# Turning the per-row maxima with a TensorE transpose through the shared PSUM slots, with fewer shift DMAs and a matching scheduler job

A Trainium2 kernel in raw Bass, reviewed for correctness before it was run.

## The reference

~~~python
import numpy as np
import jax
import jax.numpy as jnp
def _softmax(x, axis=-1):
    return jax.nn.softmax(x, axis=axis)
def _gelu(x):
    return jax.nn.gelu(x, approximate=True)
def _silu(x):
    return jax.nn.silu(x)
def _sigmoid(x):
    return jax.nn.sigmoid(x)
def _layernorm(x, axis=-1, eps=1e-05):
    m = jnp.mean(x, axis=axis, keepdims=True)
    v = jnp.var(x, axis=axis, keepdims=True)
    return (x - m) / jnp.sqrt(v + eps)
def _scatter_add(tgt, idx, src, axis=0):
    return tgt.at[idx].add(src)
def _segment_sum(src, seg, n):
    return jax.ops.segment_sum(src, seg, n)
kernel_name = 'mk_prb_d1_jaxref_r4_c800f6'
def setup_inputs(seed: int=0):
    np.random.seed(seed)
    _w = jnp.asarray
    def _L0_attn_setup():
        import jax, jax.numpy as jnp
        import numpy as np
        B, S, D = (2, 512, 256)
        N_HEADS, N_KV_HEADS = (16, 4)
        HEAD_DIM = D // N_HEADS
        KV_GROUPS = N_HEADS // N_KV_HEADS
        ROPE_BASE = 10000.0
        def _apply_rope(t, cos, sin):
            t1, t2 = jnp.split(t, 2, axis=-1)
            return jnp.concatenate([t1 * cos - t2 * sin, t1 * sin + t2 * cos], axis=-1)
        key = jax.random.key(seed)
        ks = jax.random.split(key, 5)
        s = 0.02
        return {'x': jax.random.normal(ks[0], (B, S, D), dtype=jnp.float32), 'wq': jax.random.normal(ks[1], (D, D), dtype=jnp.float32) * s, 'wk': jax.random.normal(ks[2], (D, N_KV_HEADS * HEAD_DIM), dtype=jnp.float32) * s, 'wv': jax.random.normal(ks[3], (D, N_KV_HEADS * HEAD_DIM), dtype=jnp.float32) * s, 'wo': jax.random.normal(ks[4], (D, D), dtype=jnp.float32) * s}
    _L0_attn_in = _L0_attn_setup()
    def _L0_ffn_setup():
        import jax, jax.numpy as jnp
        import numpy as np
        B, N, D = (4, 512, 256)
        SPARSITY = 0.01
        key = jax.random.key(seed)
        k1, k2, k3 = jax.random.split(key, 3)
        x = jax.random.normal(k1, (B, N, D), dtype=jnp.float32)
        spatial = jax.random.normal(k2, (D, D), dtype=jnp.float32) * 0.02
        freq = jnp.fft.fft(spatial, axis=-1)
        k = int(D * SPARSITY)
        mag = jnp.abs(freq)
        kth = jax.lax.top_k(mag, k)[0][:, -1:]
        w_sparse = jnp.where(mag >= kth, freq, 0.0 + 0j)
        bias = jax.random.normal(k3, (D,), dtype=jnp.float32) * 0.01
        return {'x': x, 'w_freq_real': jnp.real(w_sparse).astype(jnp.float32), 'w_freq_imag': jnp.imag(w_sparse).astype(jnp.float32), 'bias': bias}
    _L0_ffn_in = _L0_ffn_setup()
    _d = {'L0_attn_x': _L0_attn_in['x'], 'L0_attn_wq': _L0_attn_in['wq'], 'L0_attn_wk': _L0_attn_in['wk'], 'L0_attn_wv': _L0_attn_in['wv'], 'L0_attn_wo': _L0_attn_in['wo'], 'L0_ffn_w_freq_real': _L0_ffn_in['w_freq_real'], 'L0_ffn_w_freq_imag': _L0_ffn_in['w_freq_imag'], 'L0_ffn_bias': _L0_ffn_in['bias']}
    _x0 = _d['L0_attn_x']
    _d['L0_attn_x'] = jax.random.normal(jax.random.fold_in(jax.random.key(seed), 1), (2, 2048, 256), dtype=_x0.dtype)
    del _x0
    return _d
def reference(L0_attn_x, L0_attn_wq, L0_attn_wk, L0_attn_wv, L0_attn_wo, L0_ffn_w_freq_real, L0_ffn_w_freq_imag, L0_ffn_bias):
    def _L0_attn_ref(x, wq, wk, wv, wo):
        import jax, jax.numpy as jnp
        import numpy as np
        B, S, D = (2, 512, 256)
        N_HEADS, N_KV_HEADS = (16, 4)
        HEAD_DIM = D // N_HEADS
        KV_GROUPS = N_HEADS // N_KV_HEADS
        ROPE_BASE = 10000.0
        def _apply_rope(t, cos, sin):
            t1, t2 = jnp.split(t, 2, axis=-1)
            return jnp.concatenate([t1 * cos - t2 * sin, t1 * sin + t2 * cos], axis=-1)
        Bx, Sx, Dx = x.shape
        q = (x @ wq).reshape(Bx, Sx, N_HEADS, HEAD_DIM)
        k = (x @ wk).reshape(Bx, Sx, N_KV_HEADS, HEAD_DIM)
        v = (x @ wv).reshape(Bx, Sx, N_KV_HEADS, HEAD_DIM)
        half = HEAD_DIM // 2
        inv_freq = 1.0 / ROPE_BASE ** (jnp.arange(0, half, dtype=jnp.float32) / half)
        pos = jnp.arange(Sx, dtype=jnp.float32)
        ang = pos[:, None] * inv_freq[None, :]
        cos = jnp.cos(ang)[:, None, :]
        sin = jnp.sin(ang)[:, None, :]
        q = _apply_rope(q, cos, sin)
        k = _apply_rope(k, cos, sin)
        k = jnp.broadcast_to(k[:, :, None, :, :], (Bx, Sx, KV_GROUPS, N_KV_HEADS, HEAD_DIM)).reshape(Bx, Sx, N_HEADS, HEAD_DIM)
        v = jnp.broadcast_to(v[:, :, None, :, :], (Bx, Sx, KV_GROUPS, N_KV_HEADS, HEAD_DIM)).reshape(Bx, Sx, N_HEADS, HEAD_DIM)
        scale = 1.0 / jnp.sqrt(jnp.float32(HEAD_DIM))
        scores = jnp.einsum('bshd,bthd->bhst', q, k) * scale
        causal = jnp.tril(jnp.ones((Sx, Sx), dtype=bool))
        scores = jnp.where(causal[None, None, :, :], scores, jnp.float32(-jnp.inf))
        attn = jax.nn.softmax(scores, axis=-1)
        out = jnp.einsum('bhst,bthd->bshd', attn, v).reshape(Bx, Sx, Dx)
        return out @ wo
    def _L0_ffn_ref(x, w_freq_real, w_freq_imag, bias):
        import jax, jax.numpy as jnp
        import numpy as np
        B, N, D = (4, 512, 256)
        SPARSITY = 0.01
        w = jax.lax.complex(w_freq_real, w_freq_imag)
        x_freq = jnp.fft.fft(x, axis=-1)
        y_freq = jnp.einsum('bnd,do->bno', x_freq, w)
        y = jnp.real(jnp.fft.ifft(y_freq, axis=-1))
        return y + bias
    x = L0_attn_x
    xn = _layernorm(x, axis=-1)
    x = x + _L0_attn_ref(xn, L0_attn_wq, L0_attn_wk, L0_attn_wv, L0_attn_wo) + _L0_ffn_ref(xn, L0_ffn_w_freq_real, L0_ffn_w_freq_imag, L0_ffn_bias)
    return x
_drawn_inputs = setup_inputs
def setup_inputs(seed=0):
    import zlib
    import numpy as np
    out = dict(_drawn_inputs(seed))
    spreads = {}
    factors = {'L0_attn_wq': 8.0,
     'L0_attn_wk': 8.0,
     'L0_attn_wv': 8.0,
     'L0_attn_wo': 8.0,
     'L0_ffn_bias': 27.383}
    for name, (base, spread) in spreads.items():
        noise = np.random.default_rng([zlib.crc32(name.encode()), seed]).standard_normal(out[name].shape)
        drawn = base * np.exp(spread * noise) if base else spread * noise
        out[name] = jnp.asarray(drawn.astype(out[name].dtype))
    for name, factor in factors.items():
        out[name] = (out[name] * factor).astype(out[name].dtype)
    return out
~~~

## The kernel before

This version passed the check below.

Parts that the change does not touch are left out, as marked.

~~~python
import concourse.bass as bass
from concourse import mybir
from contextlib import ExitStack
def attention_fourier_block(nc, x, wq, wk, wv, wo, w_re, w_im, bias, dft, rope, out):
    fp32 = mybir.dt.float32
    bf16 = mybir.dt.bfloat16
    f32r = mybir.dt.float32r
    ALU = mybir.AluOpType
    ACT = mybir.ActivationFunctionType
    AX = mybir.AxisListType
    P = 128
    NB, SEQ, D = x.shape
    KV = 4
    HD = wk.shape[1] // KV
    NH = D // HD
    R = NH // KV
    N8 = HD // 2
    KD = KV * HD
    KC = D // P
    CH = 512
    CT = CH // P
    NJ = SEQ // CH
    CHUNKS = NB * NJ
    STEPS = CHUNKS * KV
    BTILES = SEQ // P
    ROWS = 3 * HD
    FULL = ROWS + 2
    HALF = 64
    KS = NJ + 1
    RING = 3
    STATS_AT = 1
    BESIDE = [4, 8, 12, 16] + [20, 24, 28, 32] + [36, 40, 44, 48] + [52, 56, 60, 62] + [66, 70, 74, 78] + [82, 86, 90, 94] + [96, 98, 100, 102] + [106] * 4
    STAGE_FIRST = (16, 17, 18, 19, 20)
    LAG = 2
    DEEP = 3
    VW = 32
    NEG = -1.0e30
    WARM = 44
    EPS = 1e-5
    QC0, KC0, VC0 = 0, D, D + P
    WCOLS = D + P + KD
    BY_HALF = (0, 2, 1, 3)
    USES = (4, 4, 2, 2)
    PART_ROWS = (0, 0, 1)
    KEY_ROWS = (0, 1, 0)
    x_v = x.rearrange("b (t p) d -> p (b t) d", p=P)
    out_v = out.rearrange("b (t p) d -> p (b t) d", p=P)
    scratch = nc.dram_tensor("parts_scratch", [CHUNKS, 2, D + KD, CH], fp32, kind="Internal").ap()
# ... lines 49 to 64 left out
    UNITS = [units(n // KV % NJ) for n in range(STEPS)]
    BEGIN = [0]
    for n in range(STEPS):
        BEGIN.append(BEGIN[-1] + len(UNITS[n]))
    TOTAL = BEGIN[STEPS]
# ... lines 70 to 74 left out
    A_USES, LAST_OF = [], []
# ... lines 76 to 78 left out
    OPENING = [("rope", 0, 0), ("rope", 1, 0), ("t", 0, 0), ("t", 0, 1), ("qk", 0), ("qk", 1), ("qk", 2)]
    OPENING += [("rope", m, k) for m in range(2) for k in range(1, NJ)]
    OPENING += [("v", 0), ("t", 1, 0), ("t", 1, 1), ("qk", 3)]
    def schedule():
# ... lines 83 to 93 left out
        aside_at, beside, asked = 0.0, 0, 0
        started, loads, waiting_x, norms = {3}, [], [], set()
        stage = [("qk", 4), ("v", 1), ("qk", 5)]
        stage += [("t", cc, c) if kind == "t" else (("qk", 3 * cc + c) if kind == "qk" else ("v", cc))
                 for cc in range(2, CHUNKS) for kind, c in (("t", 0), ("t", 1), ("qk", 0), ("qk", 1), ("qk", 2), ("v", 0))]
        back = [("e", cc, h) if kind == "e" else (("e2", cc, h) if kind == "e2" else ("e3", cc, h, i))
                for cc in range(CHUNKS) for h in range(2) for kind, i in (("e", 0), ("e2", 0), ("e3", 0), ("e3", 1))]
        normed = {}
        on_at = {}
        pooled = {}
        big = 1.0e9
        def add_pool(ready, rank, job):
            nonlocal asked
            asked += 1
            pool_jobs.append((ready, rank, asked, job))
        def run_pool(until):
            nonlocal pool_free
            while pool_jobs:
                at = max(pool_free, min(e[0] for e in pool_jobs))
                if at > until:
                    return
# ... lines 115 to 126 left out
                elif job[0] == "r":
# ... lines 128 to 135 left out
                    else:
                        parts_at[m] = pool_free
                        if m + 1 in qc_at and m + 1 not in started:
                            started.add(m + 1)
                            add_pool(max(pool_free, qc_at[m + 1]), 1.0, ("r", m + 1, 0))
                        issue_dma(pool_free, ("store", m))
                elif job[0] == "add":
                    _, cc, h, i = job
                    adds[cc, h, i] = pool_free
                    if i == 1:
                        issue_dma(pool_free, ("out", cc, h))
        def issue_dma(ready, job):
            nonlocal sp_free, dma_free
            start = max(sp_free, ready + 0.1)
            count = {"shift": 8, "store": 4, "kload": 6, "qload": 6, "out": 1, "x": 1}[job[0]]
            size = {"shift": 0.01, "store": 0.5, "kload": 0.8, "qload": 1.5, "out": 0.25, "x": 0.5}[job[0]]
            sp_free = start + count * (0.62 if job[0] in ("shift", "store") else 0.45)
            dma.append(job)
            if job[0] == "shift":
                shifted[job[1]] = sp_free + 2.3
                return
            dma_free = max(dma_free, start + 0.5) + size / 0.2
            landed = max(dma_free, sp_free) + 2.0
            if job[0] == "store":
                stored[job[1]] = landed
                m = job[1]
# ... lines 162 to 164 left out
            elif job[0] == "out":
                outs[job[1], job[2]] = landed
                if job[2] == 1 and job[1] + NJ < CHUNKS:
                    waiting_x.append((landed, job[1] + NJ))
            elif job[0] == "x":
                x_at[job[1]] = landed
            elif job[0] == "qload":
                q_ready[job[1]] = landed
        def run_dma():
# ... lines 174 to 191 left out
            for cc in range(2, CHUNKS):
                if cc not in norms and cc - 1 in xnT_at and cc in x_at and x_at[cc] <= now:
                    norms.add(cc)
                    add_pool(max(xnT_at[cc - 1], x_at[cc]), 1.5, ("n", cc))
        def full(kind, took, ready):
            nonlocal now, mode
            start = max(now, half[0], half[1], ready) + (0.15 if mode == "half" else 0.0)
            half[0] = half[1] = start + took
            now, mode = start + took - 0.1, kind
            return start + took + 0.12
        def rows(h, took, ready):
            nonlocal now, mode
            start = max(now, half[h], ready)
# ... lines 205 to 209 left out
            return start + took + 0.12
        def on_act(end, took, ready=0.0):
            nonlocal act
            act = max(act, end + 0.07, ready) + took
            return act
        def on_dve(end, took):
            nonlocal dve
            dve = max(dve, end + 0.07) + took
            return dve
        def bank_ready():
            return ring[len(ring) - RING] if len(ring) >= RING else 0.0
        def slot_ready():
            return slots[len(slots) - 2] if len(slots) >= 2 else 0.0
        def take(job, done):
# ... lines 224 to 271 left out
        def back_ready():
# ... lines 273 to 280 left out
            return max(on_at.get((cc, h), big), bank_ready())
        def do_b():
            nonlocal next_b
            g, k = next_b
# ... lines 285 to 298 left out
        def do_a():
# ... lines 300 to 304 left out
            per = len(heads) // 2
            end = rows(a_part, per * max(0.19, w * 0.00046) + (0.08 if diag else 0.0), a_ready())
            pe.append(("a", len(slots), a_part))
            if a_part == 1:
                a_part = 0
                return
            a_part = 1
            next_a += 1
            seq_a.append(use)
            slots.append(on_dve(end, 0.154 + 0.001042 * 2 * per * w) + 0.1)
            if use == LAST_OF[n]:
                dve += 0.95
                issue_dma(dve, ("shift", n))
                if n == STATS_AT:
                    dve += 6.5
        def do_v():
            nonlocal next_v
            g = next_v
            n, u = where(g)
            w = CH - UNITS[n][u][1]
            end = full("values", 2 * max(0.1, w * 0.00088), v_ready())
            pe.append(("pv", g))
            pv_at.append(end)
            next_v += 1
            if u == len(UNITS[n]) - 1:
                copied.append(on_act(end, 0.53))
        def do_stage():
            job = stage.pop(0)
            took = {"t": 0.45, "qk": 1.75, "v": 1.0}[job[0]]
# ... lines 334 to 349 left out
            else:
                take(job, on_act(end, 0.32))
        def do_back():
            job = back[0]
            ready = back_ready()
# ... lines 355 to 376 left out
        while next_v < TOTAL or back:
            run_pool(now)
            run_dma()
            ready = {"a": a_ready(), "b": b_ready(), "v": v_ready(), "s": stage_ready(), "e": back_ready()}
            soon = now + 0.05
            choice = None
            step = min(where(min(next_b[0], TOTAL - 1))[0], STEPS - 1)
            first_s = step in STAGE_FIRST and ready["s"] <= soon
            aside = "s" if first_s else ("e" if ready["e"] <= soon else ("s" if ready["s"] <= soon else None))
            if aside and beside >= BESIDE[step] and min(ready["a"], ready["b"], ready["v"]) < big:
                aside = None
            if a_part == 0:
                choice = "a" if not (ready["b"] <= soon and pe[-1][0] != "b") else "b"
            elif aside and pe and pe[-1][0] == "pv" and now - aside_at > 2.5 and act - now > 0.5:
                choice = aside
            elif ready["a"] <= soon and dve - now < 1.4:
                choice = "a"
            elif ready["b"] <= soon and act - now < 1.2:
                choice = "b"
            elif ready["v"] <= soon:
                choice = "v"
            elif aside:
                choice = aside
            elif ready["a"] <= soon:
                choice = "a"
            elif ready["b"] <= soon:
                choice = "b"
            else:
                first = min(ready.values())
                assert first < big, (ready, next_b, next_v, next_a, stage[:1], back[:1])
                choice = min(("a", "b", "v"), key=lambda k: ready[k])
                if ready[choice] > first + 1.0 and (beside < BESIDE[step] or ready[choice] == big):
                    choice = min(ready, key=lambda k: ready[k])
            if choice in ("s", "e"):
                aside_at = now
                beside += 1
            {"a": do_a, "b": do_b, "v": do_v, "s": do_stage, "e": do_back}[choice]()
        now += 1000.0
        run_pool(now)
        return pe, pool, dma, bank, seq_a
    PE_ORDER, POOL_ORDER, DMA_ORDER, BANK, SEQ_A = schedule()
    for k, job in enumerate(OPENING):
        BANK[job] = k
    LAST_USE = [SEQ_A.index(use) for use in LAST_OF]
    ROOTS_JOB = ("b", BEGIN[STATS_AT + 2], 0)
    ROOTS_BACK = next(job[1] for job in PE_ORDER[PE_ORDER.index(ROOTS_JOB):] if job[0] == "a") + 2
    ACT_ORDER, waiting = [], []
    for job in PE_ORDER:
        if job[0] == "pv":
            n, u = where(job[1])
            if u == 0:
                ACT_ORDER += waiting
                waiting = []
            if u == len(UNITS[n]) - 1:
                waiting.append(("sums", n))
        elif job[0] == "e":
            ACT_ORDER += waiting
            waiting = []
        elif job[0] != "a":
            ACT_ORDER.append(job)
            if job[0] == "b":
                ACT_ORDER += waiting
                waiting = []
    ACT_ORDER += waiting
    def back_job(e):
        return SEQ_A.index(("e", e // 2, e % 2))
    def last_bank(g):
        n, u = where(g)
        return BANK["s", g, UNITS[n][u][2] - 1]
    def diag_of(g):
        n, u = where(g)
        return UNITS[n][u][3]
    ctx = ExitStack()
    with ctx:
        def sb(name, shape, dt):
            return ctx.enter_context(nc.sbuf_tensor(name, shape, dt))
        def pb(name, shape, dt):
            return ctx.enter_context(nc.psum_tensor(name, shape, dt))
        def sem(name):
            return ctx.enter_context(nc.semaphore(name))
# ... lines 457 to 492 left out
        stat = sb("stat", [P, CHUNKS * CT, 2], fp32)
        var = sb("var", [P, CHUNKS * CT], fp32)
        std = sb("std", [P, CHUNKS * CT], fp32)
        rstd = sb("rstd", [P, CHUNKS * CT], fp32)
        tmp = sb("tmp", [P, CHUNKS * CT], fp32)
        tmp2 = sb("tmp2", [P, CHUNKS * CT], fp32)
        pmax = sb("pmax", [P, R, CT, NJ], fp32)
        smax = sb("smax", [P, R * CT], fp32)
        spart = sb("spart", [P, 2, 2, R * CT // 2], f32r)
        spartT = sb("spartT", [P, 2, 2 * R * CT], fp32)
        rl = sb("rl", [P, 2, NH], fp32)
        psA = pb("psA", [P, 4, 512], fp32)
        psS = pb("psS", [P, RING, 512], fp32)
        psO = pb("psO", [P, 512], fp32)
        S = {name: sem(name) for name in (
            "wqk_in", "wv_in", "rope_in", "rest_in", "dft_in", "bias_in", "wo_in", "x_two_in",
            "ident_ready", "const_ready", "ones_ready", "rep_ready", "rest_ready", "negated", "w_ready", "dft_first", "t_copied", "dft_second", "m_copied",
            "bn_ready", "stat_ready", "var_ready", "std_ready", "newton",
            "xn_first", "xn_ready", "bias_added",
            "first_turn", "first_sum", "first_parts", "turn_done", "parts_done", "stored_0", "stored_1",
            "q_first_in", "q_in_0", "q_in_1", "k_in_0", "k_in_1",
            "bank_full", "bank_free", "a_full", "a_free", "pv_done", "o_copied", "diag_masked",
            "smax_ready", "spart_ready", "spartT_ready", "shift_in_0", "shift_in_1",
            "rl_ready", "o_normed", "out_ready", "out_stored")}
        x_in = [sem(f"x_in{c}") for c in range(NJ)]
        stored = (S["stored_0"], S["stored_1"])
        q_in = (S["q_in_0"], S["q_in_1"])
        k_in = (S["k_in_0"], S["k_in_1"])
        shift_in = (S["shift_in_0"], S["shift_in_1"])
        def tile_of(m, t):
            return rep_first[:, m, t] if t < CT else (rep_cos, rep_sin)[m][:, t - CT]
        def slot_of(cc):
# ... lines 525 to 531 left out
        FIRST = (0, 1, 2)
# ... lines 533 to 540 left out
        def _(sp):
            def store(m):
                if m in FIRST:
                    sp.wait_ge(S["first_parts"], 2 * FIRST.index(m) + 2)
                else:
                    sp.wait_ge(S["parts_done"], 2 * turned_by_pool(m) + 2)
# ... lines 547 to 549 left out
                for half in range(2):
                    for part in range(2):
                        rows = scratch[cc, part, at:at + w * HD, :].rearrange("(h m n) s -> m h n s", m=2, n=N8)
                        sp.dma_start(rows[half], parts[half * HALF:half * HALF + w * N8, m % 2, part, :].bitcast(fp32)).then_inc(stored[m % 2], 16)
            def load_k(cc):
                sp.wait_ge(stored[3 * cc % 2], 16 * (stores_before(3 * cc) + 4))
# ... lines 556 to 571 left out
            def load_first_q(t, rest):
                m = 1 + t
                sp.wait_ge(stored[m % 2], 16 * (stores_before(m) + 4))
                steps = slice(1, KV) if rest else slice(0, 1)
                at = slice(t * P + 2 * HD, (t + 1) * P) if rest else slice(t * P, t * P + 2 * HD)
                for row, part in enumerate(PART_ROWS):
                    sp.dma_start(q_st[t * HALF + row * HD:t * HALF + (row + 1) * HD, steps, :, :].rearrange("d g r s -> d (g r) s").bitcast(fp32),
                                 scratch[0, part, at, :].rearrange("(h d) s -> d h s", d=HD)).then_inc(q_in[0] if rest else S["q_first_in"], 16)
            def load_shift(n):
                sp.wait_ge(S["spartT_ready"], n + 1)
                for t in range(2):
                    rows = q_st[t * HALF + ROWS:t * HALF + FULL, n % (2 * KV), :, :].bitcast(fp32)
                    rows = rows.rearrange("o r (i k s) -> o (r i) k s", i=CT, k=CT)
                    for k in range(CT):
                        sp.dma_start(rows[:, :, k, :], spartT[32 * k + 16 * t:32 * k + 16 * (t + 1), n % 2, :]).then_inc(shift_in[n % 2], 16)
            def store_out(cc, h):
                sp.wait_ge(S["out_ready"], CT * cc + 2 * h + 2)
                sp.dma_start(out_v[:, CT * cc + 2 * h:CT * cc + 2 * h + 2, :], x_sb[:, xt(cc, 2 * h):xt(cc, 2 * h) + 2, :]).then_inc(S["out_stored"], 16)
            for m in range(2):
                sp.dma_start(rope_sb[:, m, 0:CT, :], rope[m, 0:CH, :].rearrange("(t p) n -> p t n", p=P)).then_inc(S["rope_in"], 16)
            for i in range(CT):
                sp.dma_start(x_sb[:, i:i + 1, :], x_v[:, i:i + 1, :]).then_inc(x_in[0], 16)
            sp.dma_start(wq_raw, wq.rearrange("(c p) n -> p c n", p=P)).then_inc(S["wqk_in"], 16)
            sp.dma_start(wk_raw, wk.rearrange("(c p) n -> p c n", p=P)).then_inc(S["wqk_in"], 16)
# ... lines 596 to 631 left out
        def _(pool):
            def half(t):
                return slice(t * HALF, (t + 1) * HALF)
            def ones_rows(slot, t):
                nc.gpsimd.memset(k_st[t * HALF + 32:(t + 1) * HALF, slot, :, :].bitcast(fp32), -1.0).then_inc(S["ones_ready"], 1)
                pool.wait_ge(S["ones_ready"], 2 * slot + t + 1)
            nc.gpsimd.memset(ident[:, :], 0.0).then_inc(S["ident_ready"], 1)
            pool.wait_ge(S["ident_ready"], 1)
            nc.gpsimd.affine_select(out=ident[:, :], in_=ident[:, :], compare_op=ALU.not_equal, fill=1.0, base=0,
# ... lines 641 to 647 left out
            for t in range(2):
# ... lines 649 to 653 left out
                for h in range(2):
                    nc.gpsimd.affine_select(out=mask_r[half(t), h, :], in_=mask_r[half(t), h, :], compare_op=ALU.is_ge, fill=NEG, base=0,
                                            pattern=[[-1, HALF]], channel_multiplier=1).then_inc(S["const_ready"], 1)
                pool.wait_ge(S["const_ready"], made + 4)
                nc.gpsimd.affine_select(out=mask_l[half(t), 1, 0:HALF], in_=mask_l[half(t), 1, 0:HALF], compare_op=ALU.not_equal, fill=1.0, base=-(HALF - 1),
                                        pattern=[[0, HALF]], channel_multiplier=1).then_inc(S["const_ready"], 1)
                nc.gpsimd.affine_select(out=mask_r[half(t), 1, :], in_=mask_r[half(t), 1, :], compare_op=ALU.not_equal, fill=NEG, base=-(HALF - 1),
                                        pattern=[[0, HALF]], channel_multiplier=1).then_inc(S["const_ready"], 1)
                pool.wait_ge(S["const_ready"], made + 6)
            def normalise(cc):
# ... lines 664 to 679 left out
            def rotate(m, s):
# ... lines 681 to 687 left out
                elif s == 1:
                    pool.wait_ge(S["turn_done"], base + 1)
                    nc.gpsimd.tensor_tensor(turn[0:HALF, 1, :], qc[HALF:P, m % 2, :], sin_sb[HALF:P, span], ALU.mult).then_inc(S["turn_done"], 1)
                    pool.wait_ge(S["turn_done"], base + 2)
                elif s == 2:
                    pool.wait_ge(S["turn_done"], base + 2)
                    nc.gpsimd.tensor_tensor(turn[HALF:P, 1, :], qc[0:HALF, m % 2, :], sin_sb[0:HALF, span], ALU.mult).then_inc(S["turn_done"], 1)
                    pool.wait_ge(S["turn_done"], base + 3)
                elif s == 3:
# ... lines 697 to 705 left out
            def add_out(cc, h, i):
                pool.wait_ge(S["bank_free"], BANK["e3", cc, h, i] + 1)
                pool.wait_ge(S["bias_added"], cc + 1)
                rows = x_sb[:, xt(cc, 2 * h + i), :]
                nc.gpsimd.tensor_tensor(rows, rows, e3_sb[:, i, :], ALU.add).then_inc(S["out_ready"], 1)
            def mask_diag(g):
                n, u = where(g)
# ... lines 713 to 762 left out
        def _(act):
            def tables(m, k):
# ... lines 765 to 769 left out
                else:
# ... lines 771 to 774 left out
                    else:
                        nc.scalar.activation(rest[0:HALF], bank[0:HALF], ACT.Copy)
                        nc.scalar.activation(rest[HALF:P], bank[HALF:P], ACT.Copy, scale=-1.0).then_inc(S["bank_free"], 1)
            def copy_xnT(cc, c):
                act.wait_ge(S["bank_full"], BANK["t", cc, c] + 1)
# ... lines 780 to 782 left out
            def copy_qk(m):
                act.wait_ge(S["bank_full"], BANK["qk", m] + 1)
                if m - 2 in FIRST:
                    act.wait_ge(S["first_turn"], 3 * FIRST.index(m - 2) + 3)
                elif m >= 2:
                    act.wait_ge(S["turn_done"], 4 * turned_by_pool(m - 2) + 3)
# ... lines 789 to 822 left out
            def copy_sums(n):
                act.wait_ge(S["pv_done"], BEGIN[n + 1])
                if n >= 2 * KV:
                    act.wait_ge(S["a_full"], back_job(2 * (n // KV - 2) + 1) + 1)
                if n == 0:
                    act.wait_ge(S["bn_ready"], CHUNKS * CT)
# ... lines 829 to 851 left out
            for c in range(KC):
                act.wait_ge(S["dft_second"], c + 1)
                nc.scalar.activation(m_sb[:, c, :], psA[:, c, 0:D], ACT.Copy).then_inc(S["m_copied"], 1)
            copy_qk(3)
            roots(2 * CT, BTILES, 2)
# ... lines 857 to 874 left out
        def _(dve):
            def moments(lo, hi, k):
                for t in range(lo, hi):
# ... lines 878 to 881 left out
                    else:
                        if t == BTILES:
                            dve.wait_ge(S["x_two_in"], 16)
                        rows = x_two[:, t - BTILES, :]
                    nc.vector.bn_stats(bn[:, t, :], rows).then_inc(S["bn_ready"], 1)
                dve.wait_ge(S["bn_ready"], hi)
                for t in range(lo, hi):
                    nc.vector.bn_aggr(stat[:, t, :], bn[:, t, :]).then_inc(S["stat_ready"], 1)
                dve.wait_ge(S["stat_ready"], hi)
                nc.vector.tensor_scalar(var[:, lo:hi], stat[:, lo:hi, 1], EPS, None, ALU.add).then_inc(S["var_ready"], 1)
            def newton(lo, hi, k):
                bt = slice(lo, hi)
                dve.wait_ge(S["std_ready"], k + 1)
                nc.vector.reciprocal(tmp[:, bt], std[:, bt]).then_inc(S["newton"], 1)
                dve.wait_ge(S["newton"], 5 * k + 1)
                nc.vector.tensor_tensor(tmp2[:, bt], tmp[:, bt], tmp[:, bt], ALU.mult).then_inc(S["newton"], 1)
                dve.wait_ge(S["newton"], 5 * k + 2)
                nc.vector.tensor_tensor(std[:, bt], tmp2[:, bt], var[:, bt], ALU.mult).then_inc(S["newton"], 1)
                dve.wait_ge(S["newton"], 5 * k + 3)
                nc.vector.tensor_scalar(tmp2[:, bt], std[:, bt], -0.5, 1.5, ALU.mult, ALU.add).then_inc(S["newton"], 1)
                dve.wait_ge(S["newton"], 5 * k + 4)
                nc.vector.tensor_tensor(rstd[:, bt], tmp[:, bt], tmp2[:, bt], ALU.mult).then_inc(S["newton"], 1)
            def rotate(m):
                dve.wait_ge(S["bank_free"], BANK["qk", m] + 1)
                span = slice(m // 3 * CH, (m // 3 + 1) * CH)
                k = FIRST.index(m)
                if k > 0:
                    dve.wait_ge(S["first_parts"], 2 * k)
                nc.vector.tensor_tensor(turn_0[0:HALF, 1, :], qc[HALF:P, m % 2, :], sin_sb[HALF:P, span], ALU.mult).then_inc(S["first_turn"], 1)
                nc.vector.tensor_tensor(turn_0[HALF:P, 1, :], qc[0:HALF, m % 2, :], sin_sb[0:HALF, span], ALU.mult).then_inc(S["first_turn"], 1)
                nc.vector.tensor_tensor(turn_0[:, 0, :], qc[:, m % 2, :], cos_sb[:, span], ALU.mult).then_inc(S["first_turn"], 1)
                dve.wait_ge(S["first_turn"], 3 * k + 3)
                nc.vector.tensor_tensor(turn_0[:, 0, :], turn_0[:, 0, :], turn_0[:, 1, :], ALU.add).then_inc(S["first_sum"], 1)
                dve.wait_ge(S["first_sum"], k + 1)
                if m >= 2:
                    dve.wait_ge(stored[m % 2], 16 * stores_before(m))
                nc.vector.tensor_copy(parts[:, m % 2, 0, :], turn_0[:, 0, :]).then_inc(S["first_parts"], 1)
                dve.wait_ge(S["first_parts"], 2 * k + 1)
                nc.vector.tensor_tensor(parts[:, m % 2, 1, :], turn_0[:, 0, :], parts[:, m % 2, 0, :].bitcast(fp32), ALU.subtract).then_inc(S["first_parts"], 1)
            def reduce(v):
                _, n, m, (heads, i, q) = SEQ_A[v]
                j = n // KV % NJ
                two = 2 * (v % 2)
                if m == 0 and n > 0:
                    dve.wait_ge(S["smax_ready"], n)
                dve.wait_ge(S["a_full"], v + 1)
                per = len(heads) // 2
                if q == j:
                    w = (i + 1) * P
                    to = pmax[:, heads[0]:heads[-1] + 1:heads[1] - heads[0], i, q].rearrange("p (o h) -> p o h", h=per)
                    nc.vector.reduce_max(to, psA[:, two:two + 2, 0:per * w].rearrange("p o (h s) -> p o h s", h=per), AX.X).then_inc(S["a_free"], 1)
                else:
                    nc.vector.reduce_max(pmax[:, heads[0]:heads[0] + 3:2, i, q], psA[:, two:two + 2, :], AX.X).then_inc(S["a_free"], 1)
            def shift(n, v):
                j = n // KV % NJ
                dve.wait_ge(S["a_free"], v + 1)
                if n > 0:
                    dve.wait_ge(S["spart_ready"], 2 * n)
                nc.vector.reduce_max(smax[:, :], pmax[:, :, :, 0:j + 1].rearrange("p r i q -> p (r i) q"), AX.X).then_inc(S["smax_ready"], 1)
                dve.wait_ge(S["smax_ready"], n + 1)
                if n > 0:
                    dve.wait_ge(S["spartT_ready"], n)
                halves = smax[:, :].rearrange("p (t x) -> p t x", t=2)
                nc.vector.tensor_copy(spart[:, :, 0, :], halves).then_inc(S["spart_ready"], 1)
                dve.wait_ge(S["spart_ready"], 2 * n + 1)
                nc.vector.tensor_tensor(spart[:, :, 1, :], halves, spart[:, :, 0, :].bitcast(fp32), ALU.subtract).then_inc(S["spart_ready"], 1)
                dve.wait_ge(S["spart_ready"], 2 * n + 2)
                if n >= 2:
                    dve.wait_ge(shift_in[n % 2], 32 * CT * (n // 2))
                nc.vector.transpose(spartT[:, n % 2, :], spart[:, :, :, :].bitcast(fp32).rearrange("p t k c -> p (t k c)")).then_inc(S["spartT_ready"], 1)
            def normalise_out(v):
                _, cc, h = SEQ_A[v]
                e = 2 * cc + h
                two = 2 * (v % 2)
                dve.wait_ge(S["a_full"], v + 1)
                o = psA[:, two:two + 2, :].rearrange("p i (g w) -> p i g w", w=VW)
                if e > 0:
                    dve.wait_ge(S["a_free"], back_job(e - 1) + 1)
                nc.vector.reciprocal(rl[:, :, :].rearrange("p i (g o) -> p i g o", o=1), o[:, :, :, HD:HD + 1]).then_inc(S["rl_ready"], 1)
                dve.wait_ge(S["rl_ready"], e + 1)
                if e > 0:
                    dve.wait_ge(S["bank_full"], BANK[("e2", cc, 0) if h == 1 else ("e2", cc - 1, 1)] + 1)
                for i in range(2):
                    o = psA[:, two + i, :].rearrange("p (g r w) -> p g r w", g=KV, r=R)
                    nc.vector.tensor_tensor(o_n[:, i, :].rearrange("p (r g d) -> p g r d", r=R, g=KV), o[:, :, :, 0:HD],
                                            rl[:, i, :].rearrange("p (g r o) -> p g r o", g=KV, o=1).broadcast_to([P, KV, R, HD]),
                                            ALU.mult).then_inc(S["o_normed"] if i == 0 else S["a_free"], 1)
            def spread(m):
                source = rope_sb[:, m, 0:CT, :].rearrange("p t (o n) -> p t o n", o=1).broadcast_to([P, CT, P // N8 // 2, N8])
                for h in range(2):
                    to = rep_first[:, m, :, h * N8:(h + 1) * N8, :]
                    if m == 1 and h == 1:
                        nc.vector.tensor_scalar(to, source, -1.0, None, ALU.mult).then_inc(S["rep_ready"], 1)
                    else:
                        nc.vector.tensor_copy(to, source).then_inc(S["rep_ready"], 1)
            def normalise(cc):
                for i in range(CT):
                    t = CT * cc + i
                    nc.vector.tensor_scalar(xn[:, i, :], x_sb[:, t, :], stat[:, t, 0:1], rstd[:, t:t + 1], ALU.subtract, ALU.mult).then_inc(S["xn_first"], 1)
            dve.wait_ge(S["rope_in"], 32)
            spread(0)
# ... lines 983 to 1000 left out
            dve.wait_ge(S["dft_in"], 48)
            nc.vector.tensor_scalar(wf[:, 2], wf[:, 0], -1.0, None, ALU.mult).then_inc(S["negated"], 1)
            moments(CT, 2 * CT, 1)
            rotate(0)
# ... lines 1005 to 1008 left out
            normalise(1)
            rotate(2)
            moments(2 * CT, BTILES, 2)
            newton(2 * CT, BTILES, 2)
            for v in range(len(SEQ_A)):
                if v == ROOTS_BACK:
                    newton(BTILES, CHUNKS * CT, 3)
                if SEQ_A[v][0] == "e":
                    normalise_out(v)
                else:
                    reduce(v)
                    if v in LAST_USE:
                        n = LAST_USE.index(v)
                        shift(n, v)
                        if n == STATS_AT:
                            moments(BTILES, CHUNKS * CT, 3)
        @block.tensor
        def _(pe):
            mm = nc.tensor.matmul
            def bank_of(job):
                at = BANK[job]
                if at >= RING:
                    pe.wait_ge(S["bank_free"], at - RING + 1)
                return psS[:, at % RING, :]
            def slot_free(v):
                if v >= 2:
                    pe.wait_ge(S["a_free"], v - 1)
                else:
                    pe.wait_ge(S["m_copied"], KC)
# ... lines 1038 to 1065 left out
            def a_use(v, o):
# ... lines 1067 to 1078 left out
                bank = psA[:, two + o, :]
                lo = (heads[o * per] // 2) * HALF
                for k in range(per):
                    last = mm(bank[:, k * w:(k + 1) * w], q_st[lo:lo + ROWS, n % (2 * KV), heads[o * per + k] % 2, i * P:(i + 1) * P],
                              k_st[lo:lo + ROWS, slot_of(cc - j + q), g, 0:w], start=(k == 0), stop=q != j)
                if q == j:
                    for h in range(2):
                        to = bank[:, 0:per * w].rearrange("p (k s) -> p k s", k=per)[:, :, w - P + h * HALF:w - P + (h + 1) * HALF]
                        last = mm(to, mask_l[lo:lo + HALF, h, :], mask_r[lo:lo + HALF, h:h + 1, :].broadcast_to([HALF, per, HALF]), start=False, stop=h == 1)
                if o == 0:
                    last.then_inc(S["a_full"], 1)
            def o_back(v):
                _, cc, h = SEQ_A[v]
                pe.wait_ge(S["o_copied"], KV * (cc + 1))
                two = slot_free(v)
                for i in range(2):
                    for g in range(KV):
                        last = nc.tensor.transpose(psA[:, two + i, g * P:(g + 1) * P], oraw[:, cc % 2 * KV + g, (2 * h + i) * P:(2 * h + i + 1) * P], ident[:, :])
                last.then_inc(S["a_full"], 1)
            def on_back(cc, h):
                pe.wait_ge(S["o_normed"], 2 * cc + h + 1)
                pe.wait_ge(S["a_free"], back_job(2 * cc + h) + 1)
                bank = bank_of(("e2", cc, h))
                for i in range(2):
# ... lines 1103 to 1110 left out
                    mm(bank[:, 0:D], xnT[:, cc % 3, c, t * P:(t + 1) * P], m_sb[:, c, :], start=(c == 0), stop=False)
                for c in range(KC):
                    last = mm(bank[:, 0:D], o_nT[:, i, c * P:(c + 1) * P], wo_sb[:, c, :], start=False, stop=(c == KC - 1))
                last.then_inc(S["bank_full"], 1)
            def scores(g, k):
                n, u = where(g)
                tile, s0, count, _ = UNITS[n][u]
                kv, hp, w = n % KV, R // count, CH - s0
                if u == 0 and k == 0:
                    pe.wait_ge(shift_in[n % 2], 32 * CT * (n // 2 + 1))
                bank = bank_of(("s", g, k))
                for h in range(hp):
                    r = BY_HALF[k] if hp == 1 else k * hp + h
                    lo = (r // 2) * HALF
                    last = mm(bank[:, h * w:(h + 1) * w], k_st[lo:lo + FULL, key_slot(n, tile), kv, tile % CT * P:(tile % CT + 1) * P],
                              q_st[lo:lo + FULL, n % (2 * KV), r % 2, s0:CH], start=True, stop=True)
                last.then_inc(S["bank_full"], 1)
            def values(g):
                n, u = where(g)
# ... lines 1130 to 1182 left out
            for job in PE_ORDER:
# ... lines 1184 to 1186 left out
                    a_use(job[1], job[2])
                elif job[0] == "pv":
                    values(job[1])
                elif job[0] == "t":
                    to_xnT(job[1], job[2])
                elif job[0] == "qk":
                    project_qk(job[1])
                elif job[0] == "v":
                    project_v(job[1])
                elif job[0] == "e":
                    o_back(job[1])
                elif job[0] == "e2":
                    on_back(job[1], job[2])
                else:
                    project_out(job[1], job[2], job[3])
_INS = ["L0_attn_x", "L0_attn_wq", "L0_attn_wk", "L0_attn_wv", "L0_attn_wo",
        "L0_ffn_w_freq_real", "L0_ffn_w_freq_imag", "L0_ffn_bias"]
def kernel(**inputs):
    import numpy as _np
# ... lines 1206 to 1210 left out
    def give(name, a):
        arrays[name] = a
        args.append(nc.dram_tensor(name, a.shape, _mybir.dt.from_np(a.dtype), kind="ExternalInput").ap())
    for name in _INS:
        give(f"in_{name}", _np.ascontiguousarray(inputs[name]))
    N = 256
# ... lines 1217 to 1221 left out
    out = nc.dram_tensor("out_0", (2, 2048, 256), _mybir.dt.float32, kind="ExternalOutput").ap()
# ... lines 1223 to 1226 left out
~~~

## The change

The row maxima of each step, split into a high and a low part, must become two rows beneath the queries. The VectorE transpose works in 32×32 blocks, so each step needed eight small DMAs to put the rows together. This version transposes the whole 128×32 tile on TensorE into a `psA` slot and copies it to `spartT` as 32 rows of 128. Two DMAs then carry the step. The build-time scheduler gains an "m" job that takes its turn among the score-maximum uses and the output transposes.

~~~diff
--- before.py
+++ after.py
@@ -99,8 +99,9 @@
         back = [("e", cc, h) if kind == "e" else (("e2", cc, h) if kind == "e2" else ("e3", cc, h, i))
                 for cc in range(CHUNKS) for h in range(2) for kind, i in (("e", 0), ("e2", 0), ("e3", 0), ("e3", 1))]
         normed = {}
         on_at = {}
+        turning = []
         pooled = {}
         big = 1.0e9
         def add_pool(ready, rank, job):
             nonlocal asked
@@ -146,9 +147,9 @@
                         issue_dma(pool_free, ("out", cc, h))
         def issue_dma(ready, job):
             nonlocal sp_free, dma_free
             start = max(sp_free, ready + 0.1)
-            count = {"shift": 8, "store": 4, "kload": 6, "qload": 6, "out": 1, "x": 1}[job[0]]
+            count = {"shift": 2, "store": 4, "kload": 6, "qload": 6, "out": 1, "x": 1}[job[0]]
             size = {"shift": 0.01, "store": 0.5, "kload": 0.8, "qload": 1.5, "out": 0.25, "x": 0.5}[job[0]]
             sp_free = start + count * (0.62 if job[0] in ("shift", "store") else 0.45)
             dma.append(job)
             if job[0] == "shift":
@@ -312,12 +313,19 @@
             next_a += 1
             seq_a.append(use)
             slots.append(on_dve(end, 0.154 + 0.001042 * 2 * per * w) + 0.1)
             if use == LAST_OF[n]:
-                dve += 0.95
-                issue_dma(dve, ("shift", n))
+                dve += 0.7
+                turning.append((dve + 0.05, n))
                 if n == STATS_AT:
                     dve += 6.5
+        def do_turn():
+            ready, n = turning.pop(0)
+            pe.append(("m", len(slots)))
+            end = full("full", 0.2, max(ready, slot_ready()))
+            seq_a.append(("m", n))
+            slots.append(on_dve(end, 0.3) + 0.1)
+            issue_dma(dve, ("shift", n))
         def do_v():
             nonlocal next_v
             g = next_v
             n, u = where(g)
@@ -384,9 +392,14 @@
             first_s = step in STAGE_FIRST and ready["s"] <= soon
             aside = "s" if first_s else ("e" if ready["e"] <= soon else ("s" if ready["s"] <= soon else None))
             if aside and beside >= BESIDE[step] and min(ready["a"], ready["b"], ready["v"]) < big:
                 aside = None
-            if a_part == 0:
+            turn_at = max(turning[0][0], slot_ready()) if turning else big
+            if a_part == 1 and turning and (turning[0][0] <= now + 0.3 or next_a == len(A_USES) or A_USES[next_a] == LAST_OF[A_USES[next_a][1]]):
+                ready["a"] = big
+            if a_part == 1 and turn_at <= soon:
+                choice = "m"
+            elif a_part == 0:
                 choice = "a" if not (ready["b"] <= soon and pe[-1][0] != "b") else "b"
             elif aside and pe and pe[-1][0] == "pv" and now - aside_at > 2.5 and act - now > 0.5:
                 choice = aside
             elif ready["a"] <= soon and dve - now < 1.4:
@@ -401,17 +414,20 @@
                 choice = "a"
             elif ready["b"] <= soon:
                 choice = "b"
             else:
+                ready["m"] = turn_at
                 first = min(ready.values())
-                assert first < big, (ready, next_b, next_v, next_a, stage[:1], back[:1])
-                choice = min(("a", "b", "v"), key=lambda k: ready[k])
+                if first == big:
+                    now += 0.2
+                    continue
+                choice = min(("a", "b", "v", "m"), key=lambda k: ready[k])
                 if ready[choice] > first + 1.0 and (beside < BESIDE[step] or ready[choice] == big):
                     choice = min(ready, key=lambda k: ready[k])
             if choice in ("s", "e"):
                 aside_at = now
                 beside += 1
-            {"a": do_a, "b": do_b, "v": do_v, "s": do_stage, "e": do_back}[choice]()
+            {"a": do_a, "b": do_b, "v": do_v, "s": do_stage, "e": do_back, "m": do_turn}[choice]()
         now += 1000.0
         run_pool(now)
         return pe, pool, dma, bank, seq_a
     PE_ORDER, POOL_ORDER, DMA_ORDER, BANK, SEQ_A = schedule()
@@ -431,14 +447,16 @@
                 waiting.append(("sums", n))
         elif job[0] == "e":
             ACT_ORDER += waiting
             waiting = []
-        elif job[0] != "a":
+        elif job[0] not in ("a", "m"):
             ACT_ORDER.append(job)
             if job[0] == "b":
                 ACT_ORDER += waiting
                 waiting = []
     ACT_ORDER += waiting
+    def turn_job(n):
+        return SEQ_A.index(("m", n))
     def back_job(e):
         return SEQ_A.index(("e", e // 2, e % 2))
     def last_bank(g):
         n, u = where(g)
@@ -498,9 +516,9 @@
         tmp2 = sb("tmp2", [P, CHUNKS * CT], fp32)
         pmax = sb("pmax", [P, R, CT, NJ], fp32)
         smax = sb("smax", [P, R * CT], fp32)
         spart = sb("spart", [P, 2, 2, R * CT // 2], f32r)
-        spartT = sb("spartT", [P, 2, 2 * R * CT], fp32)
+        spartT = sb("spartT", [2 * R * CT, 2, P], fp32)
         rl = sb("rl", [P, 2, NH], fp32)
         psA = pb("psA", [P, 4, 512], fp32)
         psS = pb("psS", [P, RING, 512], fp32)
         psO = pb("psO", [P, 512], fp32)
@@ -511,9 +529,9 @@
             "xn_first", "xn_ready", "bias_added",
             "first_turn", "first_sum", "first_parts", "turn_done", "parts_done", "stored_0", "stored_1",
             "q_first_in", "q_in_0", "q_in_1", "k_in_0", "k_in_1",
             "bank_full", "bank_free", "a_full", "a_free", "pv_done", "o_copied", "diag_masked",
-            "smax_ready", "spart_ready", "spartT_ready", "shift_in_0", "shift_in_1",
+            "smax_ready", "spart_ready", "shift_in_0", "shift_in_1",
             "rl_ready", "o_normed", "out_ready", "out_stored")}
         x_in = [sem(f"x_in{c}") for c in range(NJ)]
         stored = (S["stored_0"], S["stored_1"])
         q_in = (S["q_in_0"], S["q_in_1"])
@@ -577,14 +595,12 @@
                 for row, part in enumerate(PART_ROWS):
                     sp.dma_start(q_st[t * HALF + row * HD:t * HALF + (row + 1) * HD, steps, :, :].rearrange("d g r s -> d (g r) s").bitcast(fp32),
                                  scratch[0, part, at, :].rearrange("(h d) s -> d h s", d=HD)).then_inc(q_in[0] if rest else S["q_first_in"], 16)
             def load_shift(n):
-                sp.wait_ge(S["spartT_ready"], n + 1)
+                sp.wait_ge(S["a_free"], turn_job(n) + 1)
                 for t in range(2):
-                    rows = q_st[t * HALF + ROWS:t * HALF + FULL, n % (2 * KV), :, :].bitcast(fp32)
-                    rows = rows.rearrange("o r (i k s) -> o (r i) k s", i=CT, k=CT)
-                    for k in range(CT):
-                        sp.dma_start(rows[:, :, k, :], spartT[32 * k + 16 * t:32 * k + 16 * (t + 1), n % 2, :]).then_inc(shift_in[n % 2], 16)
+                    rows = q_st[t * HALF + ROWS:t * HALF + FULL, n % (2 * KV), :, :].bitcast(fp32).rearrange("o r (i s) -> o (r i) s", i=CT)
+                    sp.dma_start(rows, spartT[t * R * CT:(t + 1) * R * CT, n % 2, :]).then_inc(shift_in[n % 2], 16)
             def store_out(cc, h):
                 sp.wait_ge(S["out_ready"], CT * cc + 2 * h + 2)
                 sp.dma_start(out_v[:, CT * cc + 2 * h:CT * cc + 2 * h + 2, :], x_sb[:, xt(cc, 2 * h):xt(cc, 2 * h) + 2, :]).then_inc(S["out_stored"], 16)
             for m in range(2):
@@ -939,17 +955,18 @@
                     dve.wait_ge(S["spart_ready"], 2 * n)
                 nc.vector.reduce_max(smax[:, :], pmax[:, :, :, 0:j + 1].rearrange("p r i q -> p (r i) q"), AX.X).then_inc(S["smax_ready"], 1)
                 dve.wait_ge(S["smax_ready"], n + 1)
                 if n > 0:
-                    dve.wait_ge(S["spartT_ready"], n)
+                    dve.wait_ge(S["a_full"], turn_job(n - 1) + 1)
                 halves = smax[:, :].rearrange("p (t x) -> p t x", t=2)
                 nc.vector.tensor_copy(spart[:, :, 0, :], halves).then_inc(S["spart_ready"], 1)
                 dve.wait_ge(S["spart_ready"], 2 * n + 1)
                 nc.vector.tensor_tensor(spart[:, :, 1, :], halves, spart[:, :, 0, :].bitcast(fp32), ALU.subtract).then_inc(S["spart_ready"], 1)
-                dve.wait_ge(S["spart_ready"], 2 * n + 2)
+            def copy_shift(n, v):
+                dve.wait_ge(S["a_full"], v + 1)
                 if n >= 2:
-                    dve.wait_ge(shift_in[n % 2], 32 * CT * (n // 2))
-                nc.vector.transpose(spartT[:, n % 2, :], spart[:, :, :, :].bitcast(fp32).rearrange("p t k c -> p (t k c)")).then_inc(S["spartT_ready"], 1)
+                    dve.wait_ge(shift_in[n % 2], 32 * (n // 2))
+                nc.vector.tensor_copy(spartT[:, n % 2, :], psA[0:2 * R * CT, 2 * (v % 2), 0:P]).then_inc(S["a_free"], 1)
             def normalise_out(v):
                 _, cc, h = SEQ_A[v]
                 e = 2 * cc + h
                 two = 2 * (v % 2)
@@ -1014,8 +1031,10 @@
                 if v == ROOTS_BACK:
                     newton(BTILES, CHUNKS * CT, 3)
                 if SEQ_A[v][0] == "e":
                     normalise_out(v)
+                elif SEQ_A[v][0] == "m":
+                    copy_shift(SEQ_A[v][1], v)
                 else:
                     reduce(v)
                     if v in LAST_USE:
                         n = LAST_USE.index(v)
@@ -1086,8 +1105,13 @@
                         to = bank[:, 0:per * w].rearrange("p (k s) -> p k s", k=per)[:, :, w - P + h * HALF:w - P + (h + 1) * HALF]
                         last = mm(to, mask_l[lo:lo + HALF, h, :], mask_r[lo:lo + HALF, h:h + 1, :].broadcast_to([HALF, per, HALF]), start=False, stop=h == 1)
                 if o == 0:
                     last.then_inc(S["a_full"], 1)
+            def turn_maxima(v):
+                n = SEQ_A[v][1]
+                pe.wait_ge(S["spart_ready"], 2 * n + 2)
+                two = slot_free(v)
+                nc.tensor.transpose(psA[0:2 * R * CT, two, 0:P], spart[:, :, :, :].bitcast(fp32).rearrange("p t k c -> p (t k c)"), ident[:, :]).then_inc(S["a_full"], 1)
             def o_back(v):
                 _, cc, h = SEQ_A[v]
                 pe.wait_ge(S["o_copied"], KV * (cc + 1))
                 two = slot_free(v)
@@ -1116,9 +1140,9 @@
                 n, u = where(g)
                 tile, s0, count, _ = UNITS[n][u]
                 kv, hp, w = n % KV, R // count, CH - s0
                 if u == 0 and k == 0:
-                    pe.wait_ge(shift_in[n % 2], 32 * CT * (n // 2 + 1))
+                    pe.wait_ge(shift_in[n % 2], 32 * (n // 2 + 1))
                 bank = bank_of(("s", g, k))
                 for h in range(hp):
                     r = BY_HALF[k] if hp == 1 else k * hp + h
                     lo = (r // 2) * HALF
@@ -1192,8 +1216,10 @@
                 elif job[0] == "qk":
                     project_qk(job[1])
                 elif job[0] == "v":
                     project_v(job[1])
+                elif job[0] == "m":
+                    turn_maxima(job[1])
                 elif job[0] == "e":
                     o_back(job[1])
                 elif job[0] == "e2":
                     on_back(job[1], job[2])
~~~

## The check

The check is the build for the chip, then a run in the instruction-level simulator with its race detector on. The run must end, and the outputs must be finite and agree with the reference within bounds. The ways it can end:

A. it passes
B. a data race: two accesses to the same memory (SBUF, PSUM or DRAM) that nothing orders, a PSUM bank conflict among them
C. a semaphore race: a wait that different increments can meet, or an increment or clear that is not ordered with a wait and can change what the wait sees
D. deadlock or hang: instructions wait on each other for ever, whether the build finds the cycle, the simulator stops, or the run times out
E. NaN or inf turns up in an output or on the way
F. wrong values: finite, but they differ from the reference by more than the check allows
G. a read of memory that was never written or still holds another tile's data, or an access out of bounds
H. the build refuses the kernel: no space, an operand or instruction that the hardware rules do not allow, or a check of the builder such as low-precision accumulation
I. the chip stops the program with an error

## The review, before the run

**PE and DVE order.** This is the likeliest place for a hang. `turn_maxima` waits for `spart_ready` at 2n+2, which `shift(n, v)` raises right after the last reduce of step n. The scheduler adds to `turning` only inside that last `do_a`, so the "m" index is always larger.
- `shift(n)` waits for `a_full` at `turn_job(n - 1) + 1`. It cannot block if turn n-1 comes before the last use of n.
- The guard `A_USES[next_a] == LAST_OF[A_USES[next_a][1]]` sets `ready["a"] = big` while a turn is pending, so that holds.
- "m" is chosen only with `a_part == 1`, because the `a_part == 0` branch precedes every other path to it. Both halves of one use therefore keep the same `len(slots)`.

**Slot counts.** Each `SEQ_A` entry gives exactly one `a_full` (`a_use` at o == 0, `o_back`, `turn_maxima`) and one `a_free` (`reduce`, `normalise_out` at i == 1, `copy_shift`). `slot_free(v)` asks for v-1, so the use two places back has been read. The other waits use `SEQ_A.index` or the entry's own `v`, so they move with the new entries.

**`spart`.** PE reads it after both DVE writes. The next step's write follows the `a_full` of the previous turn. Safe.

**`spartT`.** Slot n%2 is rewritten after `shift_in[n % 2] >= 32 * (n // 2)`. Two DMAs of 16 make 32 per step, and n//2 earlier steps share the parity. For n=6 the wait is 96, from steps 0, 2 and 4. The scores of step 6 wait for 128. The DMA of n+2 cannot start before that of n has landed, so no later increment can meet an earlier wait.

**`q_st` shift rows.** Slot n%8 was last read by the scores of n-8. Those precede m(n) on PE, and m(n) leads through `a_full`, `copy_shift` and `a_free` to `load_shift`. Ordered.

**Layout.** R·CT is 16. Column t·16 + k·8 + c of `spart` becomes row t·16 + k·8 + c. The DMA takes rows 16t to 16t+15 into `[2, 8, 128]`, so o=k and c=(r%2)·4+i. That matches `smax` ordered by r then i. The unequal shapes `[2,8,128]` and `[16,128]` are of the kind that passed as `[2,8,32]` and `[16,32]`.

**Transpose legality.** Input is fp32 `[128,32]` and output fp32 `[32,128]` at partition 0, within one bank. `ident` is already used by `o_back` into fp32 `psA`. By the Trainium skill's PSUM page, a start clears the bank over the quadrants written. Only quadrant 0 is touched here, and the next `a_use` covers all 128 partitions with `start=(k == 0)`. All 32 columns of `spart` are written, so no NaN passes through the identity product, and the values pass unchanged.

**ACT.** "m" is kept out of `ACT_ORDER`. `copy_sums(0)` waits for `bn_ready` from the moments after step 1. It is flushed only after a step 1 score job, which comes after that last use. `newton` at `ROOTS_BACK` waits for a root whose PE job precedes that index by at least two uses.

**SP.** A shift joins the DMA order at `do_turn`, after everything it needs. In the scheduler, `first == big` with a turn pending cannot occur, because `ready["m"]` is finite. Otherwise time advances until pool or DMA work completes. The old assertion is gone, so a truly stuck schedule would spin at build time, but no new cycle is visible.

**Space.** `spartT` grows from 256 to 1024 bytes per partition. SBUF looks well used: `q_st` and `k_st` alone appear to need about 72 KiB. The allocations are not all visible, so the extra 768 bytes cannot be fully closed. The removed `spartT_ready` has no use left in the visible code.

**Least trusted.** The regenerated static order and its interaction with hand-derived waits in parts not shown, then the SBUF margin.

Chances: A 72%, B 4%, C 3%, D 7%, E 1%, F 4%, G 2%, H 6%, I 1%.

Forecast: A.

## The result

The version passed the check. It also gave the right result on a Trainium2 chip.

## An earlier try

An earlier version of this change deadlocked:

~~~text
DeadlockException: Deadlock detected!
simulate(): machine quiescent with 68 timeline(s) still parked — deadlock:
  core 0 I-1428: parked on SemWait { wait: SyncWait { sync_type: semaphore, id: 139, ant_name: Some("bank_full"), wait_mode: sem_ge_imm, wait_value: Some(21), wait_reg: None }, receive_overhead_ns: 8 }
  core 0 I-1430: parked on DeviceAcquire { device: Engine { engine: Activation, component: WAIT_STAGE }, role: OTHER, parts: DeviceParts { mask: 65535, mode: 0 } }
  core 0 I-1432: parked on DeviceAcquire { device: Engine { engine: Activation, component: WAIT_STAGE }, role: OTHER, parts: DeviceParts { mask: 65535, mode: 0 } }
  core 0 I-1434: parked on DeviceAcquire { device: Engine { engine: Activation, component: WAIT_STAGE }, role: OTHER, parts: DeviceParts { mask: 65535, mode: 0 } }
  core 0 I-1436: parked on DeviceAcquire { device: Engine { engine: Activation, component: WAIT_STAGE }, role: OTHER, parts: DeviceParts { mask: 65535, mode: 0 } }
  core 0 I-1438: parked on DeviceAcquire { device: Engine { engine: Activation, component: WAIT_STAGE }, role: OTHER, parts: DeviceParts { mask: 65535, mode: 0 } }
[cut]
~~~

From that version to this one:

~~~diff
--- before.py
+++ after.py
@@ -387,38 +387,41 @@
             run_dma()
             ready = {"a": a_ready(), "b": b_ready(), "v": v_ready(), "s": stage_ready(), "e": back_ready()}
             soon = now + 0.05
             choice = None
             step = min(where(min(next_b[0], TOTAL - 1))[0], STEPS - 1)
             first_s = step in STAGE_FIRST and ready["s"] <= soon
             aside = "s" if first_s else ("e" if ready["e"] <= soon else ("s" if ready["s"] <= soon else None))
             if aside and beside >= BESIDE[step] and min(ready["a"], ready["b"], ready["v"]) < big:
                 aside = None
-            if turning and a_part == 1 and max(turning[0][0], slot_ready()) <= soon:
+            turn_at = max(turning[0][0], slot_ready()) if turning else big
+            if a_part == 1 and turning and (turning[0][0] <= now + 0.3 or next_a == len(A_USES) or A_USES[next_a] == LAST_OF[A_USES[next_a][1]]):
+                ready["a"] = big
+            if a_part == 1 and turn_at <= soon:
                 choice = "m"
             elif a_part == 0:
                 choice = "a" if not (ready["b"] <= soon and pe[-1][0] != "b") else "b"
             elif aside and pe and pe[-1][0] == "pv" and now - aside_at > 2.5 and act - now > 0.5:
                 choice = aside
             elif ready["a"] <= soon and dve - now < 1.4:
                 choice = "a"
             elif ready["b"] <= soon and act - now < 1.2:
                 choice = "b"
             elif ready["v"] <= soon:
                 choice = "v"
             elif aside:
                 choice = aside
             elif ready["a"] <= soon:
                 choice = "a"
             elif ready["b"] <= soon:
                 choice = "b"
             else:
-                ready["m"] = max(turning[0][0], slot_ready()) if turning else big
+                ready["m"] = turn_at
                 first = min(ready.values())
                 if first == big:
                     now += 0.2
                     continue
                 choice = min(("a", "b", "v", "m"), key=lambda k: ready[k])
                 if ready[choice] > first + 1.0 and (beside < BESIDE[step] or ready[choice] == big):
                     choice = min(ready, key=lambda k: ready[k])
             if choice in ("s", "e"):
                 aside_at = now
~~~

## Which parts matter

Each of these was run through the same check:

- the change without its part at lines 502 to 586 (from `spartT = sb("spartT", [P, 2, 2 * R * CT], fp32)`) of the kernel before: was refused by the build ("AssertionError: tensor_copy partition size mismatch: AP[0] has 128 partitions, AP[1] has 32 partitions /   line 1251, in kernel: attention_fourier_block(nc, *args, out) /   line 892, in attention_fourier_block: @block.vector")
- the change without its part at lines 943 to 1018 (from `dve.wait_ge(S["spartT_ready"], n)`) of the kernel before: was refused by the build ("AssertionError: transpose partition size mismatch: AP[0] has 32 partitions, AP[1] has 128 partitions /   line 1246, in kernel: attention_fourier_block(nc, *args, out) /   line 890, in attention_fourier_block: @block.vector")
- the change without its part at lines 1090 to 1196 (from `def o_back(v):`) of the kernel before: was refused by the build ("IndexError: tuple index out of range /   line 1242, in kernel: attention_fourier_block(nc, *args, out) /   line 1044, in attention_fourier_block: @block.tensor")

## Why

**PE and DVE in one static order.** This is the place the earlier try decides. Its diff to this version touches only the scheduler's choice of the next job, and that version deadlocked.

The new dependence is in `shift`: `dve.wait_ge(S["a_full"], turn_job(n - 1) + 1)`. It keeps `spart` from being rewritten before PE has transposed it.

The code gives the shape of a cycle. Let v be the last use of step n+1 and t the index of turn n.
- On DVE, `reduce(v)` raises `a_free` to v+1. `shift(n+1)` then waits for `a_full` at t+1, and entry v+1 comes only after it.
- On PE, entries v+1 and v+2 can run. Entry v+3 needs `a_free` at v+2 through `pe.wait_ge(S["a_free"], v - 1)` in `slot_free`.

If t is v+3 or more, DVE waits for turn n, which lies later on PE. PE waits for the read of entry v+1, which lies later on DVE. By these waits alone, a turn at v+1 or v+2 would still run.

The present guard sets `ready["a"] = big` when the next use is a `LAST_OF` one and a turn is pending. It also does so when the turn is due by `now + 0.3`. Turn n therefore stands before the last use of step n+1.

Without it, `min(("a", "b", "v", "m"), key=lambda k: ready[k])` gives a tie to "a". A turn could then be put off again and again while both wait for the same slot. This is inferred: `a_ready` is not printed.

**One index per entry.** "m" is chosen only with `a_part == 1`. Between the two halves of a use, `len(slots)` has not moved, so a turn there would take the same index as the use (not run). Each entry raises `a_full` once and `a_free` once.

**DMA counts.** A step now issues two shift DMAs, so it adds 32. `scores` asks for `32 * (n // 2 + 1)`, and `copy_shift` asks for `32 * (n // 2)` before it rewrites `spartT[:, n % 2, :]`. Leaving `32 * CT` in `scores` would ask for 128 at step 0, where only 32 come from that step, and step 2 reuses the semaphore only later (not run).

**PSUM.** The turn writes one bank of slot v%2, after the use two places back has been read. DVE reads it after `dve.wait_ge(S["a_full"], v + 1)`. The transpose covers partitions 0–31. The next `a_use` starts each bank with `start=(k == 0)`, so nothing accumulates on the turned maxima.

**Layout.** Column t·16 + k·8 + c of `spart` becomes the same row of `spartT`. Rows 16t to 16t+15 hold the high and low parts of half t, four query tiles for each of two heads. The DMA's `"o r (i s) -> o (r i) s"` walks them in that order.

**Runs with a part left out.** All three were refused by the build. The old `spartT` shape clashed with the 32-row copy. The old DVE transpose clashed with the new shape. Without the PE part, the two-element "m" job reached `project_out(job[1], job[2], job[3])`. They show that the pieces must change together, and say nothing about ordering.

**Not settled.** The printed deadlock text shows one wait for `bank_full` at 21, whose engine is not named, and five lines that name the Activation engine. The PE and DVE lines are cut or not shown, so the cycle above is read from the code. Which condition of the guard was needed was not run separately.

## On a chip

A simulator pass leaves open whether the waits hold on a chip; here a chip run is reported and its result was right. The Trainium skill's PSUM page says engines that meet in one bank and quadrant raise an error on the chip, and the code's `a_full` and `a_free` waits keep PE and DVE apart there. That one reported run does not show how much timing margin remains.

## The review in hindsight

The forecast was right, and the deciding step was this one: "`shift(n)` waits for `a_full` at `turn_job(n - 1) + 1`. It cannot block if turn n-1 comes before the last use of n. The guard ... so that holds." That is the scheduler choice the earlier try lacked, and the review also put the static order first among its least trusted places.

It stopped short of working out what the guard prevents. It counted no indices for a late turn, which would have shown that two places of slack exist and that the third closes the cycle through `slot_free`. It also did not mention the `now + 0.3` condition, or that `min` over `("a", "b", "v", "m")` favours "a" on a tie.

One smaller step rests on an assertion: the scores of step n-8 "precede m(n) on PE", with no line quoted. The `shift_in` arithmetic, the row order and the remark on `a_part` were worked out and stand.

## What to carry to other kernels

When a job is added to a build-time order shared by two in-order engines, list each new wait that points at another job's index. Then check how far that job may slide before the slot ring closes a cycle. Something must enforce that bound when the order is made; here a rule in the scheduler does, and the version without it deadlocked while the version with it passed. The build refused the three half-made changes run here, but it did not refuse the bad order, which deadlocked only in the simulator.
